# A change to a kernel

A Trainium2 kernel in raw Bass. Each change is traced through the code before it is run; then its result is given, and at the end why.

## The inputs

The reference program's inputs, by name, type and shape:

~~~text
x: float32 [4096, 128]
adj: float32 [4096, 4096]
L0_gnn_x2: float32 [4096, 128]
L0_gnn_eps1: float32 [1]
L0_gnn_eps2: float32 [1]
L0_gnn_W1: float32 [3, 128, 128]
L0_gnn_b1: float32 [3, 128]
L0_gnn_W2: float32 [3, 128, 128]
L0_gnn_b2: float32 [3, 128]
L0_gnn_Wm: float32 [128, 256]
L0_gnn_bm: float32 [128]
L1_gnn_W: float32 [128, 128]
L1_gnn_b: float32 [128]
~~~

## The kernel

This version passes the check below. Parts that the changes do not touch are left out, as marked.

~~~python
from contextlib import ExitStack
import concourse.bass as bass
from concourse import mybir
F32 = mybir.dt.float32
F32R = mybir.dt.float32r
ALU = mybir.AluOpType
ACT = mybir.ActivationFunctionType
P = 128
N = 4096
QUARTERS = 4
QW = N // QUARTERS
KB = QW // P
HB = KB // 2
JB = N // P
PAIRS = JB // 2
CW = 512
CH = QW // CW
M = 2 * CH
LAYERS = 3
RAW = 4
RAW2 = 4
SPLIT = 4
SPLIT2 = SPLIT + 2
LN_EPS = 1e-5
LAST = QUARTERS - 1
QUADS = tuple((0, 1, LAST * 2 + c) + tuple(m for m in range(2, JB // 4) if m != LAST * 2 + c) for c in range(CH))
HALF_UNITS = JB // CH
TW = CW // 2
TAIL = ((0, 4), (4, 6), (6, 8))
TINY = 1.1754944e-38
W1_AT = 0
W2_AT = W1_AT + LAYERS * P
WM_AT = W2_AT + LAYERS * P
WO_AT = WM_AT + 2 * P
BM_AT = WO_AT + P
BO_AT = BM_AT + P
B1_AT = BO_AT + P
B2_AT = B1_AT + LAYERS
EPS_AT = B2_AT + LAYERS
PARAMS = EPS_AT + 2
PE_DENSE = ({3: 0, 5: 1, 8: 2}, {1: 0, 3: 1, 5: 2})
PE_MERGE = (10, 6)
DVE_SPLIT_H = {4: 1, 6: 2}
PE_PROJECT = 1
PE_WARM = 8
AHEAD_OF_PE = (SPLIT, SPLIT2)
ACT_EVACUATE = (2, 2)
ACT_RELU = ({k + SPLIT: l for k, l in PE_DENSE[0].items()}, {4: 0, 6: 1, 7: 2})
DVE_RESIDUAL = (PE_MERGE[0] + SPLIT, PE_MERGE[1] + SPLIT)
STATISTICS = (2, 2)
TB = 32
GROUPS = P // TB
DVE_AGGREGATE = tuple(k + 1 + KB // s for k, s in zip(DVE_RESIDUAL, STATISTICS))
DVE_DEGREES = (DVE_RESIDUAL[0] + 1, 13)
DVE_FACTORS = (DVE_AGGREGATE[0] + 2, 16)
ACT_NORM_LAST = 29
DVE_TURN = (5, 2)
DVE_BASE = 10
DVE_BASE_LAST = 20
DVE_SHIFT = tuple(k + 2 for k in DVE_AGGREGATE)
ACT_NORM = (22, 20)
ACT_COPY_AY = 3
DVE_MAKE_Y = (KB + 4, 2 * KB + 4, 3 * KB + 3, 23)
NORM_BLOCKS = (2, 2)
ACT_ROUND_Y = tuple(k + 1 for k in DVE_MAKE_Y)
DVE_SPLIT_Y = tuple(k + 2 for k in DVE_MAKE_Y)
DVE_SECOND_BASE = DVE_SPLIT_Y[:2] + (JB + 26, 2 * JB + 28)
AHEAD = 3
# ... lines 69 to 71 left out
ACT_SQUARES = DVE_STATISTICS2 + 1
# ... lines 73 to 75 left out
X_PIECES = [(0, 0, 2), (0, 2, 4), (0, 4, KB), (1, 0, HB), (1, HB, KB), (2, 0, KB), (3, 0, KB)]
X_PIECE_AT = {KB * q + k: i for i, (q, k, _) in enumerate(X_PIECES)}
X_PIECE_START = [2 * P * P * sum(k1 - k0 for _, k0, k1 in X_PIECES[:i]) for i in range(len(X_PIECES))]
FIRST_TILE = [(0, 0, 0), (0, 0, 2), (0, 1, 0), (0, 1, 2), (0, 0, 1), (1, 0, 0),
              (1, 1, 0), (1, 0, 1), (0, 1, 1), (1, 1, 1), (1, 0, 2), (1, 1, 2)]
SECOND_TILE = [(b, c, k) for c in range(CH) for b in range(2) for k in (0, 2)]
SECOND_TILE += [(b, c, 1) for c in range(CH) for b in range(2)]
WOVEN = 3 * KB
FIRST_ENDS = JB + KB - 1
SLOT1 = (4, 5, 0, 1, 6, 2, 3, 7)
X_AFTER = {1: 1, 3: 2, 5: 3, 8: 4, 13: 5, 20: 6}
def build(nc, a_t, head, early, x12, params, scratch, out):
    with ExitStack() as ctx:
        def sb(name, shape, dt=F32):
            return ctx.enter_context(nc.sbuf_tensor(name, shape, dt))
        def sem(name):
            return ctx.enter_context(nc.semaphore(name))
        x1hi = sb("x1hi", [P, QUARTERS, QW], F32R)
        x1lo = sb("x1lo", [P, QUARTERS, QW], F32R)
        with ExitStack() as first_use:
            x2s = first_use.enter_context(nc.sbuf_tensor("x2s", [P, QUARTERS, 2, QW], F32R))
            hlo = first_use.enter_context(nc.sbuf_tensor("hlo", [P, M, CW], F32R))
        raw2 = sb("raw2", [P, RAW2, 2, QW])
        yt = sb("yt", [P, KB, P])
        outn = sb("outn", [P, QW])
        with ExitStack() as first_layer:
            rowsum = first_layer.enter_context(nc.sbuf_tensor("rowsum", [P, QW], F32))
            turned = first_layer.enter_context(nc.sbuf_tensor("turned", [P, QW], F32))
# ... lines 104 to 106 left out
        raw = sb("raw", [P, RAW, 2, QW])
        with ExitStack() as until_turned:
            rowsum_all = until_turned.enter_context(nc.sbuf_tensor("rowsum_all", [P, QW], F32))
        ahi_extra = [sb(f"ahi_extra{i}", [P, QW], F32R) for i in range(SPLIT2 - SPLIT)]
        with ExitStack() as whole:
            h = whole.enter_context(nc.sbuf_tensor("h", [P, M, CW], F32))
        h_rest = sb("h_rest", [P, M, CW], F32R)
        ahi = sb("ahi", [P, SPLIT, QW], F32R)
        alo = sb("alo", [P, SPLIT, QW], F32R)
        hhi = sb("hhi", [P, M, CW], F32R)
        xb = sb("xb", [P, KB, P])
# ... lines 118 to 122 left out
        par = sb("par", [P, PARAMS])
# ... lines 124 to 145 left out
        ps = [ctx.enter_context(nc.psum_tensor(f"ps{i}", [P, CW], F32)) for i in range(M)]
        pd = ctx.enter_context(nc.psum_tensor("pd", [P, M, CW], F32))
# ... lines 148 to 168 left out
        h_ready = sem("h_ready")
        hhi_ready = sem("hhi_ready")
        hlo_ready = sem("hlo_ready")
        dense_done = sem("dense_done")
        merge_done = sem("merge_done")
        xb_step = sem("xb_step")
        xb_ready = sem("xb_ready")
        turned_ready = sem("turned_ready")
        partial_ready = sem("partial_ready")
# ... lines 178 to 183 left out
        z_ready = sem("z_ready")
# ... lines 185 to 192 left out
        xn_ready = sem("xn_ready")
# ... lines 194 to 213 left out
        gain_ready = sem("gain_ready")
        whi_ready = sem("whi_ready")
        wlo_ready = sem("wlo_ready")
        as_f32 = lambda ap: ap.bitcast(F32)
        def x_piece(i):
            _, k0, k1 = X_PIECES[i]
            at = X_PIECE_START[i]
            if i == 0:
                return x12[at:at + P * 2 * (k1 - k0) * P].rearrange("(t p w) -> t p w", p=P, t=2)
            return x12[at:at + P * 2 * (k1 - k0) * P].rearrange("(p t w) -> p t w", p=P, t=2)
        def wait(eng, s, value):
            if not isinstance(value, int) or value > 0:
                eng.wait_ge(s, value)
# ... lines 227 to 235 left out
        def raw_tile(layer, n):
            p = n // 2
            if layer == 0:
                return raw[:, p % RAW, n % 2, :]
            p = SLOT1[p % (RAW + RAW2)]
            return raw[:, p, n % 2, :] if p < RAW else raw2[:, p - RAW, n % 2, :]
# ... lines 242 to 248 left out
        def unit(n):
            c, i = n // HALF_UNITS, n % HALF_UNITS
            return c, 4 * QUADS[c][i // 2] + 2 * (i % 2)
# ... lines 252 to 261 left out
        def identities_last(n):
            return LAST * KB + sum(len(squares_of(i)) for i in range(n + 1))
        def slot(layer, q, n):
            return (q * JB + n) % SPLIT2 if layer == 1 else n % SPLIT
        def ring_hi(layer, q, n):
            i = slot(layer, q, n)
            return ahi[:, i, :] if i < SPLIT else ahi_extra[SPLIT2 - 1 - i][:, :]
# ... lines 269 to 271 left out
        def used_ahead(layer, q, n):
            at = q * JB + (layer * QUARTERS * JB + n + 1)
            if layer == 1 and q * JB + n >= SPLIT:
                return at - SPLIT2 if q * JB + n >= SPLIT2 else 0
            return at - SPLIT
        def identities(q, n):
            return q * KB + min(max(n - q * KB + 1, 0), KB)
        def bias_rows(at):
            return par[:, at:at + P].rearrange("p (o d) -> p o d", o=1).to_broadcast([P, KB, P])
        def quarter(t, q):
            if isinstance(q, int):
                return t[:, q, :].rearrange("p (k d) -> p k d", d=P)
            return t[:, bass.ds(q, 1), :].rearrange("p o (k d) -> p (o k) d", d=P)
        block = ctx.enter_context(nc.Block())
        @block.sync
        def _(sp):
            def load_x(i):
                q, k0, k1 = X_PIECES[i]
                if q == 2:
                    sp.wait_ge(x_split, 2 * 3)
                if q == 3:
                    sp.wait_ge(x_split, 2 * 5)
                place = 2 * (q % 2)
                sp.dma_start(xn[:, place:place + 2, k0 * P:k1 * P], x_piece(i)).then_inc(x_in[i], 16)
# ... lines 296 to 313 left out
            def load0(g, s):
                sp.wait_ge(raw_used, g * RAW + (s + 1 - RAW))
                load(raw[:, s], g * RAW + s).then_inc(raw_in[s], 16)
            def load2(g):
                sp.wait_ge(block_used, (QUARTERS - 1) * JB + (g + 1) * KB)
                load(raw2[:, g], SLOT1.index(RAW + g)).then_inc(raw2_in[g], 16)
            def spread_partial(q):
                sp.wait_ge(partial_ready, q + 1)
                sp.dma_start(scratch, partial[:, :]).then_inc(scratch_written, 16)
            def gather_partial(q):
                sp.wait_ge(scratch_written, q * 16 + 16)
                source = scratch.rearrange("(g r) b -> r g b", g=GROUPS)
                for to in range(GROUPS):
                    sp.dma_start(regrouped[to * TB:(to + 1) * TB, :, :], source).then_inc(regrouped_in, 16)
            groups = QUARTERS * PAIRS // RAW
            per_quarter = PAIRS // RAW
            def load_quarter(q, count):
                for i in range(count):
                    for s in range(RAW):
                        load0(q * per_quarter + i, s)
                        if i == 2 and s == 0:
                            gather_partial(q - 1)
                    if i == 1:
                        spread_partial(q - 1)
            for g in (1, 2):
                for s in range(RAW):
                    load0(g, s)
                load_x(4 + g)
            for s in range(RAW):
                load0(3, s)
            with sp.Fori(1, QUARTERS - 1) as q:
                load_quarter(q, per_quarter)
            load_quarter(QUARTERS - 1, per_quarter - 1)
            load2(0)
            for s in range(RAW):
                load0(groups - 1, s)
                if s == 1:
                    load2(1)
            for s in range(RAW):
                sp.wait_ge(raw_used, groups * RAW + s + 1 - RAW)
                load(raw[:, s], SLOT1.index(s)).then_inc(raw_in[s], 16)
                if s == 1:
# ... lines 356 to 392 left out
        def _(pe):
            def products(q, layer, n, stationary, first_wait, place=None):
# ... lines 395 to 413 left out
                for b, c, k in order:
# ... lines 415 to 434 left out
                    if n == JB - 1 and k == 1 and (b, c) != banks[-1]:
                        mm.then_inc(ay_done if layer else ax_done, 1)
                mm.then_inc(block_used, 1)
            def dense(q, l, plan):
                for m in range(M):
                    if plan == 0:
                        wait(pe, hlo_ready, q * (LAYERS * M) + (M * l + m + 1))
                        passes = ((whi, hhi), (whi, hlo), (wlo, hhi))
                    elif l:
                        wait(pe, hlo_ready, q * (LAYERS * M) + (M * (l - 1) + m + 1))
                        passes = ((whi, hhi), (whi, h_rest), (wlo, hhi))
                    else:
                        wait(pe, h_ready, q * (4 * M) + (M * l + m + 1))
                        passes = ((par, h),)
                    at = (W1_AT, W2_AT)[m // CH] + l * P
                    for k, (w, a) in enumerate(passes):
                        mm = pe.matmul(pd[:, m, :], w[:, at:at + P], a[:, m, :], start=(k == 0),
                                       stop=(k == len(passes) - 1))
                    mm.then_inc(dense_done, 1)
            def merge(q):
                wait(pe, h_ready, q * (4 * M) + 4 * M)
                for k in range(KB):
                    for b in range(2):
                        mm = pe.matmul(merged[:, k, :], h[:, CH * b + k // 4, (k % 4) * P:(k % 4 + 1) * P],
                                       par[:, WM_AT + b * P:WM_AT + (b + 1) * P],
                                       start=(k % 4 == 0 and b == 0), stop=(k % 4 == 3 and b == 1),
                                       skip_group_check=True)
                mm.then_inc(merge_done, 1)
            def mlp_step(q, n, plan):
                if n in PE_DENSE[plan]:
                    if n == min(PE_DENSE[plan]):
                        wait(pe, raw_used, q * PAIRS + PAIRS)
                        wait(pe, z_ready, q)
                    dense(q, PE_DENSE[plan][n], plan)
                if n == PE_MERGE[plan]:
                    merge(q)
            def layer0_quarter(q, before):
                def empty(bank):
                    if before is not None:
                        wait(pe, h_ready, before * (4 * M) + (bank + 1))
                for n in range(JB):
                    if before is None and n and n in X_PIECE_AT:
                        pe.wait_ge(x_split, 2 * X_PIECE_AT[n] + 2)
                    products(q, 0, n, ((x1hi, x1lo), (x2hi, x2lo)), empty)
                    if before is not None:
                        mlp_step(before, n, 0)
            def project(q, chunks=CH, blocks=range(KB)):
                wait(pe, ay_copied, q * CH + chunks)
                pe.wait_ge(z_ready, q + QUARTERS)
                for k in blocks:
                    to, first = (merged_last(k), blocks[0]) if q is LAST else (merged[:, k, :], k - k % 4)
                    mm = pe.matmul(to, h[:, k // 4, (k % 4) * P:(k % 4 + 1) * P],
                                   par[:, WO_AT:WO_AT + P], start=(k == first),
                                   stop=(k % 4 == 3 or k == blocks[-1]), skip_group_check=True)
                mm.then_inc(project_done, 1)
# ... lines 490 to 524 left out
            def layer1_first():
                for p in range(2 * JB):
                    q, n = woven(p)
                    if q == 0 and n % KB == 0:
                        pe.wait_ge(y_ready, n // KB + 1)
                    products(q, 1, n, ((x1hi, x1lo),),
                             lambda bank: pe.wait_ge(h_ready, LAST * 4 * M + CH * q + bank + 1), divmod(p, JB))
                    if p < JB:
                        mlp_step(LAST, p, 1)
                    if p == FIRST_ENDS + 1 + PE_PROJECT:
                        project(0)
            def layer1_quarter(q, before):
                for n in range(JB):
                    products(q, 1, n, ((x1hi, x1lo),),
                             lambda bank: pe.wait_ge(ay_copied, (q - 2) * CH + (bank + 1)))
                    if n == PE_PROJECT:
                        project(before)
# ... lines 542 to 544 left out
            layer0_quarter(0, None)
            pe.wait_ge(const_ready, 2 + GROUPS)
            pe.wait_ge(params_in, 16)
            pe.wait_ge(wlo_ready, 1)
            with pe.Fori(1, QUARTERS) as q:
                layer0_quarter(q, q - 1)
            layer1_first()
            for q in range(2, QUARTERS - 1):
                layer1_quarter(q, q - 1)
            last_quarter()
# ... lines 555 to 558 left out
        def _(act):
            def round_x(i, pair=(0, 1)):
                q, k0, k1 = X_PIECES[i]
                act.wait_ge(x_in[i] if i else x2_in, 16)
                for b in pair:
                    act.activation(x_hi_parts[b][:, q, k0 * P:k1 * P], xn[:, 2 * (q % 2) + b, k0 * P:k1 * P],
                                   ACT.Copy).then_inc(x_hi, 1)
            def round_a(q, layer, n):
# ... lines 567 to 596 left out
                wait(act, block_used, used_ahead(layer, q, n))
                act.activation(ring_hi(layer, q, n), raw_tile(layer, n), ACT.Copy).then_inc(hi_ready, 1)
            def round_h(q, l, m):
                wait(act, h_ready, q * (4 * M) + (M * l + m + 1))
                act.activation(hhi[:, m, :], h[:, m, :], ACT.Copy).then_inc(hhi_ready, 1)
            def evacuate(q):
                for m in range(M):
                    if m < M - 1:
                        wait(act, ax_done, q * (M - 1) + (m + 1))
                    else:
                        wait(act, block_used, q * JB + JB)
                    act.activation(h[:, m, :], ps[m][:, :], ACT.Identity,
                                   scale=gain[:, m // CH:m // CH + 1]).then_inc(h_ready, 1)
            def relu(q, l, plan):
                for m in range(M):
                    wait(act, dense_done, q * (LAYERS * M) + (M * l + m + 1))
                    at = (B1_AT, B2_AT)[m // CH] + l
                    act.activation(h[:, m, :], pd[:, m, :], ACT.Relu,
                                   bias=par[:, at:at + 1]).then_inc(h_ready, 1)
                    if plan == 0 and l < LAYERS - 1:
                        round_h(q, l + 1, m)
                    if plan == 1 and l < LAYERS - 1:
                        act.activation(hhi[:, m, :], pd[:, m, :], ACT.Relu,
                                       bias=par[:, at:at + 1]).then_inc(hhi_ready, 1)
            def normalise(done, dst, ready, blocks):
                wait(act, norm_ready, done)
                for k in blocks:
                    i = act.activation(dst(k), z[:, k, :], ACT.Identity,
                                       scale=rstd[:, k:k + 1], bias=nshift[:, k:k + 1])
                    if k % HB == HB - 1:
                        i.then_inc(ready, 1)
            def mlp_step(q, n, plan):
                if n == ACT_EVACUATE[plan]:
                    evacuate(q)
                if plan == 0 and n in (ACT_EVACUATE[0] + 1, ACT_EVACUATE[0] + 2):
                    for m in range(CH):
                        round_h(q, 0, CH * (n - ACT_EVACUATE[0] - 1) + m)
                if n in ACT_RELU[plan]:
                    relu(q, ACT_RELU[plan][n], plan)
                at, size = ACT_NORM[plan], NORM_BLOCKS[plan]
                if plan == 1:
                    if at <= n < at + KB // size:
                        last_y(range(size * (n - at), size * (n - at + 1)))
                elif at <= n < at + KB // size:
                    if isinstance(q, int):
                        to = lambda k: xn[:, q, k * P:(k + 1) * P]
                    else:
                        to = lambda k: xn[:, bass.ds(q, 1), k * P:(k + 1) * P].rearrange("p o d -> p (o d)")
                    normalise(q + 1, to, xn_ready, range(size * (n - at), size * (n - at + 1)))
            def last_y(blocks):
                if blocks[0] == 0:
                    act.wait_ge(y_scales_ready, 2)
                    act.wait_ge(y_ready, LAST)
                for k in blocks:
                    i = act.activation(yt[:, k, :], z[:, k, :], ACT.Identity,
                                       scale=y_scale[:, k:k + 1], bias=y_shift[:, k:k + 1])
                if k == KB - 1:
                    i.then_inc(yt_ready, 1)
# ... lines 655 to 681 left out
            def layer0_quarter(q, before):
                for n in range(JB):
                    round_a(q, 0, n)
                    if before is not None:
                        mlp_step(before, n, 0)
                    elif n in X_AFTER:
                        round_x(X_AFTER[n])
                    if q is QUARTERS - 1 and n in ACT_ROUND_Y[:QUARTERS - 1]:
                        round_y(ACT_ROUND_Y.index(n))
# ... lines 691 to 699 left out
            def layer1_first():
                for p in range(2 * JB):
                    round_a(p // JB, 1, p % JB)
                    if p < JB:
                        mlp_step(LAST, p, 1)
                    if p == ACT_ROUND_Y[LAST]:
                        round_y(LAST)
                    if ACT_NORM_LAST <= p < ACT_NORM_LAST + KB:
                        normalise(QUARTERS, lambda k: xn[:, LAST, k * P:(k + 1) * P], xn_ready, (p - ACT_NORM_LAST,))
                    quarter_done(0, p - FIRST_ENDS - 1)
            def layer1_quarter(q, before):
                for n in range(JB):
                    round_a(q, 1, n)
                    if before == 1:
                        quarter_done(0, n + 2 * JB - FIRST_ENDS - 1)
                    quarter_done(before, n)
                    if q == LAST and n == HALF_UNITS + SPLIT2 - 1:
                        act.wait_ge(block_used, (QUARTERS + LAST) * JB + HALF_UNITS)
                        act.activation(h[:, 0, :], ps[2][:, :], ACT.Copy).then_inc(ay_copied, 1)
# ... lines 719 to 721 left out
            act.wait_ge(params_in, 16)
            act.wait_ge(gain_ready, 1)
            act.activation(whi[:, :], par[:, 0:WM_AT], ACT.Copy).then_inc(whi_ready, 1)
            with act.Fori(1, QUARTERS - 1) as q:
                layer0_quarter(q, q - 1)
            layer0_quarter(QUARTERS - 1, QUARTERS - 2)
            layer1_first()
# ... lines 729 to 741 left out
        def _(dve):
            def split_x(i, pair=(0, 1)):
                q, k0, k1 = X_PIECES[i]
                for b in pair:
                    if i == 0 and b == 0:
                        dve.wait_ge(x1_rounded, 1)
                    else:
                        dve.wait_ge(x_hi, 2 * i + b)
                    dve.tensor_tensor(x_lo_parts[b][:, q, k0 * P:k1 * P], xn[:, 2 * (q % 2) + b, k0 * P:k1 * P],
                                      as_f32(x_hi_parts[b][:, q, k0 * P:k1 * P]), ALU.subtract).then_inc(x_split, 1)
            def split_a(q, layer, n):
                if layer == 0 and n < 2 and isinstance(q, int) and q == 0:
                    for c in range(CH):
                        dve.wait_ge((hi_half, hi_ready)[c], n + 1)
                        dve.tensor_tensor(alo[:, n, c * CW:(c + 1) * CW], raw[:, 0, n, c * CW:(c + 1) * CW],
                                          as_f32(ahi[:, n, c * CW:(c + 1) * CW]),
                                          ALU.subtract).then_inc((lo_half, lo_ready)[c], 1)
                    if n == 0:
                        split_x(0, (1,))
                    return
                wait(dve, hi_ready, q * JB + (layer * QUARTERS * JB + n + 1))
                dve.tensor_tensor(ring_lo(layer, q, n), raw_tile(layer, n),
                                  as_f32(ring_hi(layer, q, n)), ALU.subtract).then_inc(lo_ready, 1)
            def sum_rows(q, n):
                tile = raw_tile(0, n)
                if n == 1:
                    wait(dve, raw_used, q * PAIRS)
                    dve.tensor_tensor(rowsum[:, :], raw[:, 0, 0, :], tile, ALU.add).then_inc(raw_used, 1)
                elif n % 2 == 0 and n:
                    wait(dve, raw_used, q * PAIRS + n // 2)
                    dve.tensor_tensor(rowsum[:, :], rowsum[:, :], tile, ALU.add).then_inc(rowsum_step, 1)
                elif n % 2:
                    wait(dve, rowsum_step, q * (PAIRS - 1) + n // 2)
                    to = rowsum_all if n == JB - 1 else rowsum
                    dve.tensor_tensor(to[:, :], rowsum[:, :], tile, ALU.add).then_inc(raw_used, 1)
            def split_h(q, l, m, plan):
                if plan == 1:
                    wait(dve, h_ready, q * (4 * M) + (M * l + m + 1))
                wait(dve, hhi_ready, q * (LAYERS * M) + (M * (l - plan) + m + 1))
                dve.tensor_tensor((hlo, h_rest)[plan][:, m, :], h[:, m, :], as_f32(hhi[:, m, :]),
                                  ALU.subtract).then_inc(hlo_ready, 1)
            def residual_base(q):
                dve.tensor_tensor(xb[:, :, :], as_f32(quarter(x1hi, q)), as_f32(quarter(x1lo, q)),
                                  ALU.add).then_inc(xb_step, 1)
            def residual_bias(q):
                wait(dve, xb_step, q + 1)
                dve.tensor_tensor(xb[:, :, :], xb[:, :, :], bias_rows(BM_AT), ALU.add).then_inc(xb_ready, 1)
            def residual(q):
                wait(dve, merge_done, q + 1)
                wait(dve, xb_ready, q + 1)
                wait(dve, xn_ready, q * 2)
                dve.tensor_tensor(z[:, :, :], merged, xb[:, :, :], ALU.add).then_inc(z_ready, 1)
            def turn_rowsums(q):
                wait(dve, raw_used, q * PAIRS + PAIRS)
                dve.transpose((outn if q is LAST else turned)[:, :], rowsum_all[:, :]).then_inc(turned_ready, 1)
            def add_turned(q):
                wait(dve, turned_ready, q + 1)
                lines = (outn if q is LAST else turned)[:, :].rearrange("p (b r) -> p b r", r=TB)
                dve.tensor_reduce(partial[:, :], lines,
                                  mybir.AxisListType.X, ALU.add).then_inc(partial_ready, 1)
            def degrees(q):
                wait(dve, regrouped_in, (q + 1) * (16 * GROUPS))
                dve.tensor_reduce(together[:, :], regrouped[:, :, :].rearrange("p g b -> p b g"),
                                  mybir.AxisListType.X, ALU.add).then_inc(together_ready, 1)
                wait(dve, together_ready, q + 1)
                dve.tensor_tensor(own[:, :], together[:, :], my_group[:, :], ALU.mult).then_inc(own_ready, 1)
                wait(dve, own_ready, q + 1)
                dve.tensor_reduce(degree[:, :], own[:, :].rearrange("p (k g) -> p k g", g=GROUPS),
                                  mybir.AxisListType.X, ALU.add).then_inc(degree_ready, 1)
                wait(dve, degree_ready, q + 1)
                dve.tensor_scalar(degc[:, :], degree[:, :], 1.0, TINY, ALU.add, ALU.max).then_inc(deg_ready, 1)
                dve.tensor_scalar(degpos[:, :], degree[:, :], 1.0, 0.0, ALU.add, ALU.is_gt).then_inc(deg_ready, 1)
            def degree_factors(q):
                wait(dve, degpow_ready, q + 1)
                wait(dve, deg_ready, q * 2 + 2)
                to = dall[:, q, :] if isinstance(q, int) else dall[:, bass.ds(q, 1), :].rearrange("p o k -> p (o k)")
                dve.tensor_tensor(to, degpow[:, :], degpos[:, :], ALU.mult).then_inc(d_ready, 1)
            def statistics(done, blocks):
                if blocks[0] == 0:
                    wait(dve, z_ready, done)
                for i in blocks:
                    dve.bn_stats(stats[:, i, :], z[:, i, :]).then_inc(stats_step, 1)
            def statistics_taken(done):
                wait(dve, stats_step, done)
            def aggregate(blocks=range(KB), last=None):
                for k in blocks:
                    i = dve.bn_aggr(mv[:, k, :], stats[:, k, :])
                    if k == (blocks[-1] if last is None else last):
                        i.then_inc(stats_ready, 1)
            def variances(aggregated, r=slice(0, KB)):
                wait(dve, stats_ready, aggregated)
                dve.tensor_scalar(vareps[:, r], mv[:, r, 1], LN_EPS, None, ALU.add).then_inc(var_ready, 1)
            def shifts(done, r=slice(0, KB)):
                wait(dve, rstd_ready, done)
                dve.scalar_tensor_tensor(out=nshift[:, r], in0=mv[:, r, 0], scalar=-1.0, in1=rstd[:, r],
                                         op0=ALU.mult, op1=ALU.mult).then_inc(norm_ready, 1)
            def mlp_step(q, n, plan):
                if plan == 0:
                    if n in (ACT_EVACUATE[0] + 1, ACT_EVACUATE[0] + 2):
                        for m in range(CH):
                            split_h(q, 0, CH * (n - ACT_EVACUATE[0] - 1) + m, 0)
                if plan == 0 and n in ACT_RELU[0] and ACT_RELU[0][n] < LAYERS - 1:
                    for m in range(M):
                        split_h(q, ACT_RELU[0][n] + 1, m, 0)
                if n == DVE_TURN[plan]:
                    turn_rowsums(q)
                if n == DVE_TURN[plan] + 1 - plan:
                    add_turned(q)
                if plan == 0 and n == DVE_BASE:
                    residual_base(q)
                if plan == 0 and n == DVE_BASE + 1:
                    residual_bias(q)
                at, size = DVE_RESIDUAL[plan] + 1, STATISTICS[plan]
                if n == at - 1:
                    residual(q)
                if n == DVE_DEGREES[plan]:
                    degrees(q)
                if at <= n < at + KB // size:
                    statistics(q + 1, range(size * (n - at), size * (n - at + 1)))
                if n == DVE_AGGREGATE[plan]:
                    if plan == 1:
                        statistics_taken((q + 1) * KB)
                    aggregate()
                    variances(q + 1)
                if n == DVE_FACTORS[plan]:
                    degree_factors(q)
                if n == DVE_SHIFT[plan]:
                    shifts(q + 1)
                    if plan == 1:
                        dve.wait_ge(d_ready, QUARTERS)
                        dve.wait_ge(norm_ready, QUARTERS)
                        dve.tensor_tensor(y_scale[:, :], rstd[:, :], dall[:, LAST, :], ALU.mult).then_inc(y_scales_ready, 1)
                        dve.tensor_tensor(y_shift[:, :], nshift[:, :], dall[:, LAST, :], ALU.mult).then_inc(y_scales_ready, 1)
# ... lines 875 to 889 left out
            def y_step(n, quarters):
                for g in quarters:
                    if g < LAST and n == DVE_MAKE_Y[g]:
                        make_y(g)
                    if n == DVE_SPLIT_Y[g]:
                        split_y(g)
                    if g < 2 and n == DVE_SECOND_BASE[g]:
                        second_base(g)
# ... lines 898 to 931 left out
                    dve.tensor_tensor(nshift[:, :], nmean[:, :], rstd[:, :], ALU.mult).then_inc(norm_ready, 1)
            def layer0_quarter(q, before):
                for n in range(JB):
                    if before is not None and n == DVE_AGGREGATE[0]:
                        statistics_taken(before * KB + KB)
                    split_a(q, 0, n)
                    if before is None and n in X_AFTER:
                        split_x(X_AFTER[n])
                    sum_rows(q, n)
                    if before is not None:
                        mlp_step(before, n, 0)
                    if q is QUARTERS - 1:
                        if n == DVE_BASE_LAST:
                            residual_base(q)
                        if n == DVE_BASE_LAST + 1:
                            residual_bias(q)
                        y_step(n, range(QUARTERS - 1))
                        if n >= JB - KB:
                            add_identity(0, n + KB - JB)
# ... lines 951 to 986 left out
            dve.wait_ge(params_in, 16)
            dve.tensor_scalar(gain[:, :], par[:, EPS_AT:EPS_AT + 2], 1.0, 1.0, ALU.add, ALU.add).then_inc(gain_ready, 1)
            dve.wait_ge(whi_ready, 1)
            dve.tensor_tensor(wlo[:, :], par[:, 0:WM_AT], as_f32(whi[:, :]), ALU.subtract).then_inc(wlo_ready, 1)
            with dve.Fori(1, QUARTERS - 1) as q:
                layer0_quarter(q, q - 1)
            layer0_quarter(QUARTERS - 1, QUARTERS - 2)
            layer1_first()
# ... lines 995 to 1057 left out
_OUT = (N, P)
def kernel(**inputs):
# ... lines 1060 to 1064 left out
    a_t = np.ascontiguousarray(a.transpose(0, 3, 5, 4, 6, 2, 1)).reshape(QUARTERS * PAIRS, P, 2, QW)
    def layers(w):
        return w.transpose(2, 0, 1).reshape(P, LAYERS * P)
    rows = lambda v: np.broadcast_to(v.reshape(1, -1), (P, v.size))
    params = np.ascontiguousarray(np.concatenate([
        layers(x["L0_gnn_W1"]), layers(x["L0_gnn_W2"]),
        x["L0_gnn_Wm"].reshape(P, 2, P).transpose(2, 1, 0).reshape(P, 2 * P),
        x["L1_gnn_W"].T, rows(x["L0_gnn_bm"]), rows(x["L1_gnn_b"]),
        x["L0_gnn_b1"].T, x["L0_gnn_b2"].T, rows(x["L0_gnn_eps1"]), rows(x["L0_gnn_eps2"]),
    ], axis=1))
    head = np.ascontiguousarray(a_t[0][:, 0].reshape(P, CH, CW).transpose(1, 0, 2))
    early = np.ascontiguousarray(a_t[:RAW].transpose(0, 2, 1, 3).reshape(2 * RAW, P, QW)[1:])
    x12 = np.stack([x["x"].reshape(QUARTERS, P, QW), x["L0_gnn_x2"].reshape(QUARTERS, P, QW)], axis=2)
    arrays = {
        "a_t": a_t,
        "head": head,
        "early": early,
        "x12": np.concatenate([(x12[q].transpose(1, 0, 2) if i == 0 else x12[q])[:, :, k0 * P:k1 * P].reshape(-1)
                               for i, (q, k0, k1) in enumerate(X_PIECES)]),
        "params": params,
    }
    nc = bacc.Bacc("TRN2", target_bir_lowering=False, num_devices=1)
    aps = [nc.dram_tensor(k, v.shape, F32, kind="ExternalInput").ap() for k, v in arrays.items()]
    scratch = nc.dram_tensor("scratch", (P, QW // TB), F32).ap()
    out = nc.dram_tensor("out", (QUARTERS, P, QW), F32, kind="ExternalOutput").ap()
    build(nc, *aps, scratch, out)
    r = run_bass_kernel_spmd(nc, [arrays], core_ids=[0])
    return r.results[0]["out"].reshape(_OUT)
~~~

## The check

Each version is built for the chip and then run in the instruction-level simulator with its race detector on. The run must end, and the outputs must be finite and agree with the reference within bounds. A version can fail by a data race, a semaphore race, a deadlock, NaN or inf, wrong values, a read of memory that it has not written, or a refusal by the build. The simulator fills memory that was never written with NaN and refuses most reads of bytes that still belong to an earlier tile. The race detector takes semaphore waits and drains, with what follows from them, as order. Queue order serves between TensorE's matmuls and transposes, except in the row-tile case below; on another engine it does not order a compute instruction's write after an earlier compute instruction's read, whatever the distance. It also counts as data races, when nothing orders them, two engines on one PSUM bank and 32-partition quadrant, reads included; two matmuls from different row tiles of one tiling mode into one bank and quadrant; and two Pool instructions in which different Q7 cores both read or both write the same 16 partitions, the cores being counted from each operand's start partition. A wait on an engine's compute instruction covers its earlier compute instructions. Most reads of SBUF or PSUM bytes last written under another tensor's name are refused, padding included.

## Change 1, to the kernel above

~~~diff
--- before.py
+++ after.py
@@ -37,7 +37,8 @@
 B1_AT = BO_AT + P
 B2_AT = B1_AT + LAYERS
 EPS_AT = B2_AT + LAYERS
-PARAMS = EPS_AT + 2
+BMC_AT = EPS_AT + 2
+PARAMS = BMC_AT + 1
 PE_DENSE = ({3: 0, 5: 1, 8: 2}, {1: 0, 3: 1, 5: 2})
 PE_MERGE = (10, 6)
 DVE_SPLIT_H = {4: 1, 6: 2}
@@ -54,10 +55,16 @@
 DVE_DEGREES = (DVE_RESIDUAL[0] + 1, 13)
 DVE_FACTORS = (DVE_AGGREGATE[0] + 2, 16)
 ACT_NORM_LAST = 29
+PE_MERGE_ACROSS = 11
+ACT_MERGED = PE_MERGE_ACROSS + SPLIT
+DVE_MERGED = ACT_MERGED + 1
+DVE_RESIDUAL_ACROSS = 22
+STATISTICS_ACROSS = 4
+DVE_AGGREGATE_ACROSS = DVE_RESIDUAL_ACROSS + 1 + KB // STATISTICS_ACROSS
+ACT_NORM_ACROSS = DVE_AGGREGATE_ACROSS + 3
 DVE_TURN = (5, 2)
 DVE_BASE = 10
-DVE_BASE_LAST = 20
-DVE_SHIFT = tuple(k + 2 for k in DVE_AGGREGATE)
+DVE_BASE_LAST = 25
 ACT_NORM = (22, 20)
 ACT_COPY_AY = 3
 DVE_MAKE_Y = (KB + 4, 2 * KB + 4, 3 * KB + 3, 23)
@@ -84,7 +91,7 @@
 FIRST_ENDS = JB + KB - 1
 SLOT1 = (4, 5, 0, 1, 6, 2, 3, 7)
 X_AFTER = {1: 1, 3: 2, 5: 3, 8: 4, 13: 5, 20: 6}
-def build(nc, a_t, head, early, x12, params, scratch, out):
+def build(nc, a_t, head, early, x12, rows, params, scratch, scratch_merged, out):
     with ExitStack() as ctx:
         def sb(name, shape, dt=F32):
             return ctx.enter_context(nc.sbuf_tensor(name, shape, dt))
@@ -96,6 +103,9 @@
             x2s = first_use.enter_context(nc.sbuf_tensor("x2s", [P, QUARTERS, 2, QW], F32R))
             hlo = first_use.enter_context(nc.sbuf_tensor("hlo", [P, M, CW], F32R))
         raw2 = sb("raw2", [P, RAW2, 2, QW])
+        with ExitStack() as first_merges:
+            wmhi = first_merges.enter_context(nc.sbuf_tensor("wmhi", [P, 2 * P], F32R))
+            wmlo = first_merges.enter_context(nc.sbuf_tensor("wmlo", [P, 2 * P], F32R))
         yt = sb("yt", [P, KB, P])
         outn = sb("outn", [P, QW])
         with ExitStack() as first_layer:
@@ -171,7 +181,13 @@
         hlo_ready = sem("hlo_ready")
         dense_done = sem("dense_done")
         merge_done = sem("merge_done")
-        xb_step = sem("xb_step")
+        merged_out = sem("merged_out")
+        merged_turned = sem("merged_turned")
+        merged_spread = sem("merged_spread")
+        merged_in = sem("merged_in")
+        wmhi_ready = sem("wmhi_ready")
+        wmlo_ready = sem("wmlo_ready")
+        xb_in = sem("xb_in")
         xb_ready = sem("xb_ready")
         turned_ready = sem("turned_ready")
         partial_ready = sem("partial_ready")
@@ -214,6 +230,7 @@
         gain_ready = sem("gain_ready")
         whi_ready = sem("whi_ready")
         wlo_ready = sem("wlo_ready")
+        splits_ahead = lambda q: (LAST * LAYERS + LAST - 1) * M if q is LAST else q * ((LAYERS + 1) * M)
         as_f32 = lambda ap: ap.bitcast(F32)
         def x_piece(i):
             _, k0, k1 = X_PIECES[i]
@@ -325,6 +342,20 @@
                 source = scratch.rearrange("(g r) b -> r g b", g=GROUPS)
                 for to in range(GROUPS):
                     sp.dma_start(regrouped[to * TB:(to + 1) * TB, :, :], source).then_inc(regrouped_in, 16)
+            def load_base(q):
+                if q is not 0:
+                    sp.wait_ge(z_ready, q)
+                src = rows[q] if isinstance(q, int) else rows[bass.ds(q, 1)].rearrange("o p w -> (o p) w")
+                sp.dma_start(xb[:, :, :], src.rearrange("p (k d) -> p k d", d=P)).then_inc(xb_in, 16)
+            def spread_merged(q):
+                sp.wait_ge(merged_turned, q + 1)
+                sp.dma_start(scratch_merged, outn[:, :]).then_inc(merged_spread, 16)
+            def gather_merged(q):
+                sp.wait_ge(merged_spread, q * 16 + 16)
+                source = scratch_merged.rearrange("(a r) (k b s) -> b r k a s", a=GROUPS, b=GROUPS, s=TB)
+                for b in range(GROUPS):
+                    to = h[b * TB:(b + 1) * TB, CH:M, :].rearrange("p c (k a s) -> p (c k) a s", a=GROUPS, s=TB)
+                    sp.dma_start(to, source[b]).then_inc(merged_in, 16)
             groups = QUARTERS * PAIRS // RAW
             per_quarter = PAIRS // RAW
             def load_quarter(q, count):
@@ -333,20 +364,29 @@
                         load0(q * per_quarter + i, s)
                         if i == 2 and s == 0:
                             gather_partial(q - 1)
+                        if q is not LAST and i == 2 and s == RAW - 1:
+                            spread_merged(q - 1)
+                        if q is not LAST and i == 3 and s == 0:
+                            gather_merged(q - 1)
                     if i == 1:
                         spread_partial(q - 1)
+                    if i == 3:
+                        load_base(q)
             for g in (1, 2):
                 for s in range(RAW):
                     load0(g, s)
                 load_x(4 + g)
             for s in range(RAW):
                 load0(3, s)
+            load_base(0)
             with sp.Fori(1, QUARTERS - 1) as q:
                 load_quarter(q, per_quarter)
             load_quarter(QUARTERS - 1, per_quarter - 1)
             load2(0)
             for s in range(RAW):
                 load0(groups - 1, s)
+                if s == 0:
+                    load_base(LAST)
                 if s == 1:
                     load2(1)
             for s in range(RAW):
@@ -438,10 +478,10 @@
             def dense(q, l, plan):
                 for m in range(M):
                     if plan == 0:
-                        wait(pe, hlo_ready, q * (LAYERS * M) + (M * l + m + 1))
+                        wait(pe, hlo_ready, splits_ahead(q) + (M * l + m + 1))
                         passes = ((whi, hhi), (whi, hlo), (wlo, hhi))
                     elif l:
-                        wait(pe, hlo_ready, q * (LAYERS * M) + (M * (l - 1) + m + 1))
+                        wait(pe, hlo_ready, splits_ahead(q) + (M * (l - 1) + m + 1))
                         passes = ((whi, hhi), (whi, h_rest), (wlo, hhi))
                     else:
                         wait(pe, h_ready, q * (4 * M) + (M * l + m + 1))
@@ -460,13 +500,23 @@
                                        start=(k % 4 == 0 and b == 0), stop=(k % 4 == 3 and b == 1),
                                        skip_group_check=True)
                 mm.then_inc(merge_done, 1)
-            def mlp_step(q, n, plan):
+            def merge_across(q):
+                for c in range(CH):
+                    for b in range(2):
+                        wait(pe, hlo_ready, splits_ahead(q) + (M * LAYERS + CH * b + c + 1))
+                        for w, a in ((wmhi, hhi), (wmhi, hlo), (wmlo, hhi)):
+                            mm = pe.matmul(pd[:, c, :], w[:, b * P:(b + 1) * P], a[:, CH * b + c, :],
+                                           start=(b == 0 and w is wmhi and a is hhi), stop=(b == 1 and w is wmlo))
+                mm.then_inc(merge_done, 1)
+            def mlp_step(q, n, plan, turned=False):
                 if n in PE_DENSE[plan]:
                     if n == min(PE_DENSE[plan]):
                         wait(pe, raw_used, q * PAIRS + PAIRS)
                         wait(pe, z_ready, q)
                     dense(q, PE_DENSE[plan][n], plan)
-                if n == PE_MERGE[plan]:
+                if turned and n == PE_MERGE_ACROSS:
+                    merge_across(q)
+                if not turned and n == PE_MERGE[plan]:
                     merge(q)
             def layer0_quarter(q, before):
                 def empty(bank):
@@ -477,7 +527,7 @@
                         pe.wait_ge(x_split, 2 * X_PIECE_AT[n] + 2)
                     products(q, 0, n, ((x1hi, x1lo), (x2hi, x2lo)), empty)
                     if before is not None:
-                        mlp_step(before, n, 0)
+                        mlp_step(before, n, 0, q is not LAST)
             def project(q, chunks=CH, blocks=range(KB)):
                 wait(pe, ay_copied, q * CH + chunks)
                 pe.wait_ge(z_ready, q + QUARTERS)
@@ -546,8 +596,10 @@
             pe.wait_ge(const_ready, 2 + GROUPS)
             pe.wait_ge(params_in, 16)
             pe.wait_ge(wlo_ready, 1)
-            with pe.Fori(1, QUARTERS) as q:
+            pe.wait_ge(wmlo_ready, 1)
+            with pe.Fori(1, QUARTERS - 1) as q:
                 layer0_quarter(q, q - 1)
+            layer0_quarter(LAST, LAST - 1)
             layer1_first()
             for q in range(2, QUARTERS - 1):
                 layer1_quarter(q, q - 1)
@@ -597,7 +649,7 @@
                 wait(act, block_used, used_ahead(layer, q, n))
                 act.activation(ring_hi(layer, q, n), raw_tile(layer, n), ACT.Copy).then_inc(hi_ready, 1)
             def round_h(q, l, m):
-                wait(act, h_ready, q * (4 * M) + (M * l + m + 1))
+                wait(act, h_ready, q * ((LAYERS + 1) * M) + (M * l + m + 1))
                 act.activation(hhi[:, m, :], h[:, m, :], ACT.Copy).then_inc(hhi_ready, 1)
             def evacuate(q):
                 for m in range(M):
@@ -607,13 +659,13 @@
                         wait(act, block_used, q * JB + JB)
                     act.activation(h[:, m, :], ps[m][:, :], ACT.Identity,
                                    scale=gain[:, m // CH:m // CH + 1]).then_inc(h_ready, 1)
-            def relu(q, l, plan):
+            def relu(q, l, plan, turned):
                 for m in range(M):
                     wait(act, dense_done, q * (LAYERS * M) + (M * l + m + 1))
                     at = (B1_AT, B2_AT)[m // CH] + l
                     act.activation(h[:, m, :], pd[:, m, :], ACT.Relu,
                                    bias=par[:, at:at + 1]).then_inc(h_ready, 1)
-                    if plan == 0 and l < LAYERS - 1:
+                    if plan == 0 and (turned or l < LAYERS - 1):
                         round_h(q, l + 1, m)
                     if plan == 1 and l < LAYERS - 1:
                         act.activation(hhi[:, m, :], pd[:, m, :], ACT.Relu,
@@ -625,15 +677,22 @@
                                        scale=rstd[:, k:k + 1], bias=nshift[:, k:k + 1])
                     if k % HB == HB - 1:
                         i.then_inc(ready, 1)
-            def mlp_step(q, n, plan):
+            def merged_to_sbuf(q):
+                wait(act, merge_done, q + 1)
+                for c in range(CH):
+                    act.activation(h[:, c, :], pd[:, c, :], ACT.Identity,
+                                   bias=par[:, BMC_AT:BMC_AT + 1]).then_inc(merged_out, 1)
+            def mlp_step(q, n, plan, turned=False):
                 if n == ACT_EVACUATE[plan]:
                     evacuate(q)
                 if plan == 0 and n in (ACT_EVACUATE[0] + 1, ACT_EVACUATE[0] + 2):
                     for m in range(CH):
                         round_h(q, 0, CH * (n - ACT_EVACUATE[0] - 1) + m)
                 if n in ACT_RELU[plan]:
-                    relu(q, ACT_RELU[plan][n], plan)
-                at, size = ACT_NORM[plan], NORM_BLOCKS[plan]
+                    relu(q, ACT_RELU[plan][n], plan, turned)
+                if turned and n == ACT_MERGED:
+                    merged_to_sbuf(q)
+                at, size = ACT_NORM_ACROSS if turned else ACT_NORM[plan], NORM_BLOCKS[plan]
                 if plan == 1:
                     if at <= n < at + KB // size:
                         last_y(range(size * (n - at), size * (n - at + 1)))
@@ -683,7 +742,7 @@
                 for n in range(JB):
                     round_a(q, 0, n)
                     if before is not None:
-                        mlp_step(before, n, 0)
+                        mlp_step(before, n, 0, q is not LAST)
                     elif n in X_AFTER:
                         round_x(X_AFTER[n])
                     if q is QUARTERS - 1 and n in ACT_ROUND_Y[:QUARTERS - 1]:
@@ -722,6 +781,7 @@
             act.wait_ge(params_in, 16)
             act.wait_ge(gain_ready, 1)
             act.activation(whi[:, :], par[:, 0:WM_AT], ACT.Copy).then_inc(whi_ready, 1)
+            act.activation(wmhi[:, :], par[:, WM_AT:WO_AT], ACT.Copy).then_inc(wmhi_ready, 1)
             with act.Fori(1, QUARTERS - 1) as q:
                 layer0_quarter(q, q - 1)
             layer0_quarter(QUARTERS - 1, QUARTERS - 2)
@@ -777,20 +837,26 @@
             def split_h(q, l, m, plan):
                 if plan == 1:
                     wait(dve, h_ready, q * (4 * M) + (M * l + m + 1))
-                wait(dve, hhi_ready, q * (LAYERS * M) + (M * (l - plan) + m + 1))
+                wait(dve, hhi_ready, splits_ahead(q) + (M * (l - plan) + m + 1))
                 dve.tensor_tensor((hlo, h_rest)[plan][:, m, :], h[:, m, :], as_f32(hhi[:, m, :]),
                                   ALU.subtract).then_inc(hlo_ready, 1)
-            def residual_base(q):
-                dve.tensor_tensor(xb[:, :, :], as_f32(quarter(x1hi, q)), as_f32(quarter(x1lo, q)),
-                                  ALU.add).then_inc(xb_step, 1)
             def residual_bias(q):
-                wait(dve, xb_step, q + 1)
+                wait(dve, xb_in, q * 16 + 16)
                 dve.tensor_tensor(xb[:, :, :], xb[:, :, :], bias_rows(BM_AT), ALU.add).then_inc(xb_ready, 1)
             def residual(q):
                 wait(dve, merge_done, q + 1)
-                wait(dve, xb_ready, q + 1)
+                wait(dve, xb_ready, q - 1)
                 wait(dve, xn_ready, q * 2)
                 dve.tensor_tensor(z[:, :, :], merged, xb[:, :, :], ALU.add).then_inc(z_ready, 1)
+            def turn_merged(q):
+                wait(dve, merged_out, q * CH + CH)
+                dve.transpose(outn[:, :], h[:, 0:CH, :].rearrange("p c w -> p (c w)")).then_inc(merged_turned, 1)
+            def residual_across(q):
+                wait(dve, merged_in, (q + 1) * (16 * GROUPS))
+                wait(dve, xb_in, q * 16 + 16)
+                wait(dve, xn_ready, q * 2)
+                dve.tensor_tensor(z[:, :, :], h[:, CH:M, :].rearrange("p c (k d) -> p (c k) d", d=P), xb[:, :, :],
+                                  ALU.add).then_inc(z_ready, 1)
             def turn_rowsums(q):
                 wait(dve, raw_used, q * PAIRS + PAIRS)
                 dve.transpose((outn if q is LAST else turned)[:, :], rowsum_all[:, :]).then_inc(turned_ready, 1)
@@ -835,37 +901,44 @@
                 wait(dve, rstd_ready, done)
                 dve.scalar_tensor_tensor(out=nshift[:, r], in0=mv[:, r, 0], scalar=-1.0, in1=rstd[:, r],
                                          op0=ALU.mult, op1=ALU.mult).then_inc(norm_ready, 1)
-            def mlp_step(q, n, plan):
+            def mlp_step(q, n, plan, turned=False):
                 if plan == 0:
                     if n in (ACT_EVACUATE[0] + 1, ACT_EVACUATE[0] + 2):
                         for m in range(CH):
                             split_h(q, 0, CH * (n - ACT_EVACUATE[0] - 1) + m, 0)
-                if plan == 0 and n in ACT_RELU[0] and ACT_RELU[0][n] < LAYERS - 1:
+                if plan == 0 and n in ACT_RELU[0] and (turned or ACT_RELU[0][n] < LAYERS - 1):
                     for m in range(M):
                         split_h(q, ACT_RELU[0][n] + 1, m, 0)
                 if n == DVE_TURN[plan]:
                     turn_rowsums(q)
                 if n == DVE_TURN[plan] + 1 - plan:
                     add_turned(q)
-                if plan == 0 and n == DVE_BASE:
-                    residual_base(q)
-                if plan == 0 and n == DVE_BASE + 1:
+                if plan == 0 and not turned and n == DVE_BASE:
                     residual_bias(q)
+                if turned and n == DVE_MERGED:
+                    turn_merged(q)
                 at, size = DVE_RESIDUAL[plan] + 1, STATISTICS[plan]
+                aggregated = DVE_AGGREGATE[plan]
+                if turned:
+                    at, size = DVE_RESIDUAL_ACROSS + 1, STATISTICS_ACROSS
+                    aggregated = DVE_AGGREGATE_ACROSS
                 if n == at - 1:
-                    residual(q)
+                    if turned:
+                        residual_across(q)
+                    else:
+                        residual(q)
                 if n == DVE_DEGREES[plan]:
                     degrees(q)
                 if at <= n < at + KB // size:
                     statistics(q + 1, range(size * (n - at), size * (n - at + 1)))
-                if n == DVE_AGGREGATE[plan]:
+                if n == aggregated:
                     if plan == 1:
                         statistics_taken((q + 1) * KB)
                     aggregate()
                     variances(q + 1)
                 if n == DVE_FACTORS[plan]:
                     degree_factors(q)
-                if n == DVE_SHIFT[plan]:
+                if n == aggregated + 2:
                     shifts(q + 1)
                     if plan == 1:
                         dve.wait_ge(d_ready, QUARTERS)
@@ -932,18 +1005,16 @@
                     dve.tensor_tensor(nshift[:, :], nmean[:, :], rstd[:, :], ALU.mult).then_inc(norm_ready, 1)
             def layer0_quarter(q, before):
                 for n in range(JB):
-                    if before is not None and n == DVE_AGGREGATE[0]:
+                    if before is not None and n == (DVE_AGGREGATE[0] if q is LAST else DVE_AGGREGATE_ACROSS):
                         statistics_taken(before * KB + KB)
                     split_a(q, 0, n)
                     if before is None and n in X_AFTER:
                         split_x(X_AFTER[n])
                     sum_rows(q, n)
                     if before is not None:
-                        mlp_step(before, n, 0)
+                        mlp_step(before, n, 0, q is not LAST)
                     if q is QUARTERS - 1:
                         if n == DVE_BASE_LAST:
-                            residual_base(q)
-                        if n == DVE_BASE_LAST + 1:
                             residual_bias(q)
                         y_step(n, range(QUARTERS - 1))
                         if n >= JB - KB:
@@ -988,6 +1059,8 @@
             dve.tensor_scalar(gain[:, :], par[:, EPS_AT:EPS_AT + 2], 1.0, 1.0, ALU.add, ALU.add).then_inc(gain_ready, 1)
             dve.wait_ge(whi_ready, 1)
             dve.tensor_tensor(wlo[:, :], par[:, 0:WM_AT], as_f32(whi[:, :]), ALU.subtract).then_inc(wlo_ready, 1)
+            dve.wait_ge(wmhi_ready, 1)
+            dve.tensor_tensor(wmlo[:, :], par[:, WM_AT:WO_AT], as_f32(wmhi[:, :]), ALU.subtract).then_inc(wmlo_ready, 1)
             with dve.Fori(1, QUARTERS - 1) as q:
                 layer0_quarter(q, q - 1)
             layer0_quarter(QUARTERS - 1, QUARTERS - 2)
@@ -1071,6 +1144,7 @@
         x["L0_gnn_Wm"].reshape(P, 2, P).transpose(2, 1, 0).reshape(P, 2 * P),
         x["L1_gnn_W"].T, rows(x["L0_gnn_bm"]), rows(x["L1_gnn_b"]),
         x["L0_gnn_b1"].T, x["L0_gnn_b2"].T, rows(x["L0_gnn_eps1"]), rows(x["L0_gnn_eps2"]),
+        x["L0_gnn_bm"].reshape(P, 1),
     ], axis=1))
     head = np.ascontiguousarray(a_t[0][:, 0].reshape(P, CH, CW).transpose(1, 0, 2))
     early = np.ascontiguousarray(a_t[:RAW].transpose(0, 2, 1, 3).reshape(2 * RAW, P, QW)[1:])
@@ -1081,12 +1155,14 @@
         "early": early,
         "x12": np.concatenate([(x12[q].transpose(1, 0, 2) if i == 0 else x12[q])[:, :, k0 * P:k1 * P].reshape(-1)
                                for i, (q, k0, k1) in enumerate(X_PIECES)]),
+        "rows": np.ascontiguousarray(x["x"].reshape(QUARTERS, P, QW)),
         "params": params,
     }
     nc = bacc.Bacc("TRN2", target_bir_lowering=False, num_devices=1)
     aps = [nc.dram_tensor(k, v.shape, F32, kind="ExternalInput").ap() for k, v in arrays.items()]
     scratch = nc.dram_tensor("scratch", (P, QW // TB), F32).ap()
     out = nc.dram_tensor("out", (QUARTERS, P, QW), F32, kind="ExternalOutput").ap()
-    build(nc, *aps, scratch, out)
+    scratch_merged = nc.dram_tensor("scratch_merged", (P, QW), F32).ap()
+    build(nc, *aps, scratch, scratch_merged, out)
     r = run_bass_kernel_spmd(nc, [arrays], core_ids=[0])
     return r.results[0]["out"].reshape(_OUT)
~~~

### Trace

1. The hunks, in order.
- Constants: `BMC_AT` is one new `par` column. `PE_MERGE_ACROSS`=11, `ACT_MERGED`=15, `DVE_MERGED`=16, `DVE_RESIDUAL_ACROSS`=22, `DVE_AGGREGATE_ACROSS`=25, `ACT_NORM_ACROSS`=28, `DVE_BASE_LAST`=25.
- `build` gains `rows` and `scratch_merged`.
- `wmhi` and `wmlo`, [P, 256] F32R, sit in a closed `ExitStack` between `raw2` and `yt`.
- `xb_step` goes; seven semaphores come.
- `splits_ahead` re-bases the `hhi_ready` and `hlo_ready` waits.
- SP: `load_base` fills `xb`; `spread_merged` copies `outn` to DRAM; `gather_merged` fills `h[:, 2:4]`.
- PE: `merge_across` writes `pd[:, 0:2]` from `wmhi`, `wmlo`, `hhi`, `hlo`; quarter LAST leaves the loop; PE waits on `wmlo_ready`.
- ACT: a fourth round of `round_h`, `merged_to_sbuf` into `h[:, 0:2]`, and the `wmhi` copy.
- DVE: a fourth round of `split_h`, `turn_merged` into `outn`, `residual_across`, the `wmlo` subtract; `residual_base` goes.
- Host: `rows`, the bias column, `scratch_merged`.

2. Do the split counts still match? Quarters 0 and 1 are turned and give 4 rounds × 4 = 16 increments each on `hhi_ready` and `hlo_ready`. Quarter 2 runs with `turned` false and gives 12. `splits_ahead` yields 0, 16, 32, and for LAST (9 + 2) × 4 = 44 = 32 + 12. `merge_across(0)` waits for 13, 15, 14, 16, which are `m` = 0, 2, 1, 3 of the fourth round, the slices `CH * b + c` that it reads. `round_h` has `(LAYERS + 1) * M` = 16 = `4 * M`, as before. The counts agree.

3. Can the new waits close a cycle?
- PE at n=11 of quarter 1 needs the `relu` and `split_h` of n=12. ACT's `round_a` at n=12 waits `block_used` ≥ 32 + 13 − 4 = 41, met by PE's n=8.
- `spread_merged(0)` follows `load0` at i=2, s=3 and waits for DVE's n=16. That step needs pair 8, loaded at i=2, s=0.
- `gather_merged(0)` follows the load of pair 12, which waits `raw_used` ≥ 25, given at DVE's n=17. `residual_across(0)` at n=22 needs pair 11 and `merged_in` ≥ 64; both are issued by then.
- `load_base(1)` waits `z_ready` ≥ 1 from n=22. `load_base(LAST)` waits `z_ready` ≥ 3 from n=14, and `residual_bias(LAST)` comes at n=25.

No cycle appears in these waits.

4. What goes with `residual_base`? Only the `xb_step` pair; `xb_in` replaces it. `xb_ready` now rises only in `residual_bias(2)` and `residual_bias(3)`, and `residual` waits `q - 1` = 1 and 2. Each `load_base(q)` waits `z_ready` ≥ q, which covers the last read of `xb`. Whether `second_base` or `residual2` count on `xb_ready` is in lines left out.

5. Where do `wmhi` and `wmlo` lie? Per partition, from the start of `first_use`:
- `x2s`: 4 × 2 × 1024 × 4 B = 32768 B, at bytes 0 to 32768.
- `hlo`: 4 × 512 × 4 B = 8192 B, at 32768 to 40960.
- The stack closes, and `raw2` takes 32768 B at 0 to 32768, exactly over `x2s`.
- In the passing code `yt` (4096 B) and `outn` (4096 B) follow, exactly over `hlo`.

The code confirms this reuse. `load2(g)` waits `block_used` before it fills `raw2[:, g]`. Plan 1 uses `h_rest` in place of `hlo`. `turn_rowsums` writes `outn` only `if q is LAST`. `DVE_MAKE_Y` starts at n=12 of the last quarter, after the last `dense` at n=8.

The new pair is allocated straight after `raw2`: `wmhi` at 32768 to 33792 and `wmlo` at 33792 to 34816. These 2048 B are the start of `yt`, and they are also `hlo[:, 0, :]`.

6. Who writes those bytes, and when?
- ACT writes `wmhi` once, and DVE writes `wmlo` once, before the quarter loops.
- At n=3 of quarter 1, `split_h(0, 0, 0, 0)` writes `hlo[:, 0, :]` over both. It does so again at n=7, 9 and 12.
- Nothing writes `wmhi` or `wmlo` again.

Is that first overwrite a race with DVE's own read of `wmhi` and write of `wmlo`? `sum_rows(1, 2)` has `wait(dve, raw_used, q * PAIRS + n // 2)` = 17, incremented by DVE's n=1 instruction, which follows the `wmlo` subtract. That wait covers the earlier DVE instructions, and `dve.wait_ge(wmhi_ready, 1)` covers ACT's write. The overwrite is ordered, so the race detector has nothing to report here. The `dense` reads of `hlo[:, 0, :]` find bytes written under their own name.

7. The first read by PE. `merge_across(0)` at c=0, b=0 waits `hlo_ready` ≥ 13, which is the very `split_h` that writes `hlo[:, 0, :]` at n=12. Its first matmul then takes `wmhi[:, 0:128]` as stationary operand. Those bytes were last written as `hlo`, on every schedule, since the wait forces that write first. The check refuses most reads of bytes last written under another tensor's name. Without that refusal the merge weights would be small residues of `h`, and the values would be wrong.

8. PSUM in `merge_across`. `pd[:, c, :]` is one bank of 512 fp32, with `start` on the first of six matmuls only. The write to bank c follows `hlo_ready` for `m` = c, which follows `relu`'s read of that bank through `h_ready` and `hhi_ready`. ACT may still read another bank at that time, which is allowed. `merged_to_sbuf` waits `merge_done`, so its reads come after both groups.

9. `outn` over `hlo[:, 2:4, :]`. `turn_merged` waits `merged_out`, which follows `merge_done`, so PE's reads of `hlo` have ended. The next `split_h` into those bytes, at n=4 of the following quarter, follows `residual_across`, which waited `merged_in` behind `merged_spread`. These accesses are ordered and each reads its own name.

10. `gather_merged`. It writes `h[:, 2:4]` after `merged_turned`; the last readers there, `round_h` and `split_h`, precede `merge_done`. The layout holds: the block transpose leaves feature `a*32+s` of column `k*128+b*32+r` at row `a*32+r`, column `k*128+b*32+s`, and the gather sends it to partition `b*32+r`, block k, feature `a*32+s`. The transfer has four dims, [32, 8, 4, 32]; the Trainium skill does not say whether the builder takes that, so nothing rests on it. `residual_across` has both SBUF inputs from partition 0.

11. Weighing. The counts, the SP waits, the PSUM banks and the reuse of `outn` all close on printed lines. One fault is certain on every schedule: `wmhi` and `wmlo` share bytes with `hlo[:, 0, :]`, which stays live through the same quarters. The overwrite is ordered, so it is not a race. It should surface at the first matmul of `merge_across(0)`, n=11 of quarter 1, as a refused read of another tensor's data. A build refusal of the four-dim gather is possible and would come earlier, but it is not shown by the code. The forecast is the stale read.

Verdict before the run: it reads memory that it has not written, or goes out of bounds (chance of passing: 2 in 100).

### Result

The version read memory that it had not written, or went out of bounds.

~~~text
RuntimeError: Attempt to read data for sbuf tensor wmhi (id: 11) accessed memory that's potentially conflicting with
  - hlo (line 104, 
~~~

## Trying a fix

Step 7 found it: the message's wmhi, id 11, is the stationary operand read there, and hlo, line 104, is the last writer; the message is cut after that line. The pair needs bytes idle through merge_across(1): those of ahi_extra[1], beyond rowsum_all, likely first written in layer 1.

~~~diff
--- before.py
+++ after.py
@@ -104,7 +104,4 @@
             hlo = first_use.enter_context(nc.sbuf_tensor("hlo", [P, M, CW], F32R))
         raw2 = sb("raw2", [P, RAW2, 2, QW])
-        with ExitStack() as first_merges:
-            wmhi = first_merges.enter_context(nc.sbuf_tensor("wmhi", [P, 2 * P], F32R))
-            wmlo = first_merges.enter_context(nc.sbuf_tensor("wmlo", [P, 2 * P], F32R))
         yt = sb("yt", [P, KB, P])
         outn = sb("outn", [P, QW])
@@ -118,4 +115,6 @@
         with ExitStack() as until_turned:
             rowsum_all = until_turned.enter_context(nc.sbuf_tensor("rowsum_all", [P, QW], F32))
+            wmhi = until_turned.enter_context(nc.sbuf_tensor("wmhi", [P, 2 * P], F32R))
+            wmlo = until_turned.enter_context(nc.sbuf_tensor("wmlo", [P, 2 * P], F32R))
         ahi_extra = [sb(f"ahi_extra{i}", [P, QW], F32R) for i in range(SPLIT2 - SPLIT)]
         with ExitStack() as whole:
~~~

The closed stack grows to 6144 B, still below the 8192 B of the two ahi_extra tensors, so the total stays. wmhi and wmlo then lie inside ahi_extra[1], ring slot 4, first written at n=4 of layer 1; ACT's wait on merge_done orders that write after PE's last read of the pair. The remaining risk is a second fault that the first hid, above all a left-out wait on xb_ready, whose total fell from 4 to 2. Chance of passing: 80 in 100.

The patched version passed the check.

The pass confirms that the pair survives under `ahi_extra[1]`, and that the feared left-out wait on `xb_ready` does not stall the run. That wait was a guess at left-out lines. The patched version was not run on a chip. The patch cures the fault: the weights now keep their bytes until their last read. It adds no wait and gives up no overlap and no part of the change.

## Why change 1 failed

The rule comes from the code and the message: a closed `ExitStack` gives its bytes to the tensors allocated next, and most reads of bytes last written under another name are refused. In the passing kernel `yt` and `outn` lie over `hlo`, and in the printed lines `outn` is written only `if q is LAST`, in plan 1, which uses `h_rest` in place of `hlo`. A chip would be harmed too (not run): the code orders the overwrite first, so the matmuls would load `hlo` residues as weights.

The trace in hindsight. Steps 5 to 7 decided it, and they hold. The result settles the doubt of steps 10 and 11: the build accepted the four-dim gather. It agrees with step 6, in that no race was reported before the read. Step 4 left `second_base` and `residual2` open as left-out lines; the patched version leaves them alone and passes, so no wait on `xb_ready` there goes unmet. The trace named no second fault, and the run showed none. Step 9 is now tested as well: the patched version still writes `outn` over `hlo[:, 2:4, :]` in `turn_merged`, and it passes.

To carry over. When a change adds an SBUF tensor after a closed `ExitStack`, add up the bytes to find every tensor that shares bytes with it, both the closed ones below it and, if its own stack closes too, the ones allocated next. Check that none of them is written between the new tensor's fill and its last read, and that the new tensor is not written between their fill and their last read.
